# Two pipelined transformer layers: softmax attention with feed-forward, polynomial attention with mixture-of-experts

A Trainium2 kernel in raw Bass, and a series of changes to it. Each change is traced through the code, then its result is given.

The kernel runs eight batch elements through two halves. Half A does a feed-forward step, causal softmax attention and a second feed-forward step; half B does a mixture of experts, causal attention with quadratic weights and a second mixture. `weave` interleaves the steps, so each trip of the loop runs A for element i + 1 beside B for element i. PE fills two rings of PSUM banks, three for A and two for B, and ACT or DVE drains them; `filled`, `act` and `dve` count fills and drains. Pool sets constants, computes the layer-norm scale and applies the causal masks, while SP moves data. The setup work counts seven increments on `setup`, four from Pool and three from DVE, and Pool, ACT, DVE and PE wait for all seven.

## The inputs

The reference program's inputs, by name, type and shape:

~~~text
L0_attn_x: float32 [8, 512, 128]
L0_attn_Wq: float32 [128, 128]
L0_attn_Wk: float32 [128, 128]
L0_attn_Wv: float32 [128, 128]
L0_attn_Wo: float32 [128, 128]
L0_attn_gamma: float32 [128]
L0_attn_beta: float32 [128]
L0_ffn_U1: float32 [128, 32]
L0_ffn_V1: float32 [32, 512]
L0_ffn_b1: float32 [512]
L0_ffn_U2: float32 [512, 32]
L0_ffn_V2: float32 [32, 128]
L0_ffn_b2: float32 [128]
L1_attn_Wq: float32 [256, 128]
L1_attn_Wk: float32 [256, 128]
L1_attn_Wv: float32 [1024, 128]
L1_attn_Wo: float32 [128, 1024]
L1_ffn_router_w: float32 [8, 128]
L1_ffn_router_bias: float32 [8]
L1_ffn_sw1: float32 [128, 256]
L1_ffn_sw3: float32 [128, 256]
L1_ffn_sw2: float32 [256, 128]
L1_ffn_ew1: float32 [8, 128, 128]
L1_ffn_ew2: float32 [8, 128, 128]
~~~

## The kernel

This version passes the check below. Parts that the changes do not touch are left out, as marked.

~~~python
from contextlib import ExitStack
from types import SimpleNamespace
import numpy as np
import concourse.bass as bass
from concourse import mybir
F32 = mybir.dt.float32
F16 = mybir.dt.float16
BF16 = mybir.dt.bfloat16
U32 = mybir.dt.uint32
ALU = mybir.AluOpType
ACT = mybir.ActivationFunctionType
AX = mybir.AxisListType
B, S, D = 8, 512, 128
P = 128
NT = S // P
LN_EPS = 1e-5
F0, R0 = 512, 32
NF = F0 // P
H0, HD0 = 16, 8
GH = 4
NG = H0 // GH
VC = 32
OFF_ROW = 96
OFF_UNIT = 64.0
H1, FEAT, HD1 = 16, 16, 64
NPAIR = H1 // 2
TAYLOR_EPS = 1e-12
HS, HR, NE = 256, 128, 8
NS = HS // P
GATE_EPS = 1e-9
MASKED = -1e30
WIDTH = [S - P * kt for kt in range(NT)]
def segment(kt, head, heads):
    if kt == 0:
        return head * S
    if kt == 1:
        return (heads + head) * S
    if kt == 3:
        return (heads + head) * S + WIDTH[1]
    return 2 * heads * S + head * WIDTH[2]
def units_of(heads):
    return ([[(0, h)] for h in range(heads)] + [[(1, h), (3, h)] for h in range(heads)]
            + [[(2, h), (2, h + 1)] for h in range(0, heads, 2)])
UNITS0, UNITS1 = units_of(GH), units_of(2)
COLS0, COLS1 = len(UNITS0) * S, len(UNITS1) * S
ORDER_A = (["load", "ffn0 0", "qkv0", "max 0", "max 1", "shift 0", "max 2", "shift 1", "exp 0", "max 3",
            "shift 2", "exp 1", "pv0 0", "shift 3", "exp 2", "turn 0", "pv0 1", "exp 3", "turn 1", "pv0 2",
            "turn 2", "pv0 3", "turn 3", "out0", "ffn0 1"])
ORDER_B = (["take", "moe 0", "qkv1", "sq 0", "sq 1", "pv1 0"]
# ... lines 50 to 75 left out
                + [(f"v{t}{c}", ("act", "dve")[c]) for t in range(NT) for c in range(2)])
    if name == "sq":
        return [(f"u{u}", "act") for u in range(len(UNITS1))]
    if name == "out1":
        return [("y", "dve")]
    return []
def ring_table(order, banks):
    table, drained = {}, {"act": 0, "dve": 0}
    listed = [(step, u, e) for step in order for u, e in ring_uses(step)]
    for n, (step, u, e) in enumerate(listed):
        drained[e] += 1
        before = table[listed[n - banks][:2]] if n >= banks else None
        table[step, u] = SimpleNamespace(n=n + 1, bank=n % banks, engine=e, count=drained[e],
                                         before=before)
    return table, SimpleNamespace(filled=len(listed), **drained)
def weave(a, b):
    cost = {"load": 0, "ffn0": 7, "qkv0": 4, "max": 3, "shift": .3, "exp": 2.3, "pv0": 2.3, "turn": .3,
            "out0": 2, "take": 0, "moe": 19, "qkv1": 11, "sq": 1.1, "pv1": 4.4, "out1": 7, "store": 0}
    def stamped(order, half):
        total = sum(cost[s.split()[0]] for s in order)
        at, out = 0.0, []
        for s in order:
            out.append((at / total, half, s))
            at += cost[s.split()[0]]
        return out
    return [(h, s) for _, h, s in sorted(stamped(a, "A") + stamped(b, "B"), key=lambda x: x[0])]
def bcast(ap, n):
    return bass.AP(ap.tensor, ap.offset, [list(x) for x in ap.ap[:-1]] + [[0, n]])
class Chain:
    def __init__(self, eng, sem, per):
        self.eng, self.sem, self.per, self.n, self.it = eng, sem, per, 0, 0
    def start(self, it):
        self.it, self.n = it, 0
    def then(self, ins, apart=None):
        self.n += 1
        ins.then_inc(self.sem, 1)
        self.eng.wait_ge(self.sem, self.it * self.per + self.n)
        if apart is not None:
            apart()
    def end(self):
        assert self.n == self.per, (self.n, self.per)
def build_program(nc, x, w, cst, out):
    ctx = ExitStack()
    with ctx:
        def sb(name, shape, dt=F32):
            return ctx.enter_context(nc.sbuf_tensor(name, shape, dt))
        def sem(name):
            return ctx.enter_context(nc.semaphore(name))
        banks = [ctx.enter_context(nc.psum_tensor(f"bank{i}", [P, S], F32)) for i in range(8)]
        ringA, accA = banks[0:3], banks[3]
        ringB, numB, denB = banks[4:6], banks[6], banks[7]
        TA, PERA = ring_table(ORDER_A, len(ringA))
        TB, PERB = ring_table(ORDER_B, len(ringB))
        ident = sb("ident", [P, P])
        identb = sb("identb", [P, P], BF16)
        negmask = sb("negmask", [P, P], BF16)
        headmask = sb("headmask", [P, GH])
        pairmask = sb("pairmask", [P, 2])
        iota8 = sb("iota8", [P, NT, NE])
        ones = sb("ones", [P, HD1])
        neghalf = sb("neghalf", [P, NT])
        epsilon = sb("epsilon", [P, NT])
        spare_dve = sb("spare_dve", [1, 1])
        w1 = sb("w1", [P, F0])
        w2 = sb("w2", [P, NF, D])
        b1 = sb("b1", [P, NF]); b2h = sb("b2h", [P, NT, D])
        wq0 = sb("wq0", [P, D]); wk0 = sb("wk0", [P, D]); wv0 = sb("wv0", [P, D]); wo0 = sb("wo0", [P, D])
        gb = sb("gb", [P, 2])
        wq1 = sb("wq1", [P, H1 * FEAT]); wk1 = sb("wk1", [P, H1 * FEAT]); wv1 = sb("wv1", [P, H1 * HD1])
        wo1 = sb("wo1", [P, NPAIR, D])
        rw = sb("rw", [P, NE]); rbias = sb("rbias", [P, NT, NE])
        sw1 = sb("sw1", [P, HS]); sw3 = sb("sw3", [P, HS]); sw2 = sb("sw2", [P, NS, D])
        ew1 = sb("ew1", [P, NE, HR]); ew2 = sb("ew2", [P, NE, D])
        def half(h):
            return SimpleNamespace(
                x=sb(f"x{h}", [P, NT, D]), ln=sb(f"ln{h}", [P, NT, D]), lnT=sb(f"lnT{h}", [P, S]),
                stats=sb(f"stats{h}", [P, NT, 6]), mv=sb(f"mv{h}", [P, NT, 2]), rstd=sb(f"rstd{h}", [P, NT]),
                vare=sb(f"vare{h}", [P, NT]), vare_ready=sem(f"vare_ready{h}"),
                spare=sb(f"spare{h}", [1, 1]), carried=sem(f"carried{h}"),
                filled=sem(f"filled{h}"), act=sem(f"drained_act{h}"), dve=sem(f"drained_dve{h}"),
                mv_ready=sem(f"mv_ready{h}"), rstd_ready=sem(f"rstd_ready{h}"), ln_ready=sem(f"ln_ready{h}"),
                hi_ready=sem(f"hi_ready{h}"), x_ready=sem(f"x_ready{h}"), dve_step=sem(f"dve_step{h}"))
        A, Bh = half("A"), half("B")
        A.ring, Bh.ring, A.T, Bh.T, A.per, Bh.per = ringA, ringB, TA, TB, PERA, PERB
        A.lns, Bh.lns = 4, 3
        A.carriers, Bh.carriers = 3 * NG, NPAIR
        A.name, Bh.name = "A", "B"
        probs = sb("probs", [P, 2, COLS0])
        hid0 = probs[:, 1, 0:NF * S].rearrange("p (f s) -> p f s", f=NF)
        p16 = probs[:, 0, :].bitcast(F16)
        q0h, q0l, k0h, k0l = (p16[:, i * S:(i + 1) * S] for i in range(4))
        kall = p16[:, 4 * S:(4 + NG) * S].rearrange("p (g s) -> p g s", g=NG)
        qmax = sb("qmax", [P, NG, S], F16)
        qexp = sb("qexp", [P, NG, S], F16)
        kpad0 = sb("kpad0", [P, H0, S], F16)
        vaug = sb("vaug", [P, NT, H0, VC])
        bmax = sb("bmax", [P, len(UNITS0) * NT])
        rmax = sb("rmax", [P, NT, H0])
# ... lines 174 to 190 left out
        idx = sb("idx", [P, NT, 8], U32); idf = sb("idf", [P, NT, 2])
        oh = sb("oh", [P, 2, NT, NE]); pick = sb("pick", [P, NT, NE]); ssel = sb("ssel", [P, NT, NE])
        den = sb("den", [P, NT, 1]); dsafe = sb("dsafe", [P, NT, 1]); half_if = sb("half_if", [P, NT, 1])
        rdn = sb("rdn", [P, NT, 1]); rsc = sb("rsc", [P, NT, 1]); flat = sb("flat", [P, NT, 1])
        gsc = sb("gsc", [P, NT, NE]); gfl = sb("gfl", [P, NT, NE]); comb = sb("comb", [P, NT, NE])
        acc = Bh.ln
        q1a = sb("q1a", [96, NPAIR, S], F16)
        kpad1 = sb("kpad1", [96, H1, S], F16)
        v1 = sb("v1", [P, NT, H1 * HD1])
        res = sb("res", [P, NT, D])
        w_ready = sem("w_ready"); setup = sem("setup"); negb_ready = sem("negb_ready")
        offset_rows = sem("offset_rows")
        lowrank = sem("lowrank"); lowrank_copied = sem("lowrank_copied"); vaug_zeroed = sem("vaug_zeroed")
        qk0_laid = sem("qk0_laid"); qk1_laid = sem("qk1_laid")
        kpad0_ready = sem("kpad0_ready"); kpad1_ready = sem("kpad1_ready")
        rmax_ready = sem("rmax_ready"); offs_ready = sem("offs_ready")
        offs_laid = [sem(f"offs_laid{g}") for g in range(NG)]
        masked0 = sem("masked0"); pv0_done = sem("pv0_done"); oT_ready = sem("oT_ready")
        mid_taken = sem("mid_taken")
        gate_ready = sem("gate_ready"); hsh_ready = sem("hsh_ready")
        moe_out = sem("moe_out"); moe_added = sem("moe_added")
        plus1 = sem("plus1"); masked1 = sem("masked1"); pv1_done = sem("pv1_done"); y_ready = sem("y_ready")
        res_free = sem("res_free")
        NW = len(w)
        DVE_A, DVE_B = 10, 45
        QK0_DMAS, QK1_DMAS = 9 * NG, 6 * NPAIR
        order_loop = weave(ORDER_A, ORDER_B)
        def steps(fns, it_of, order):
            for h, step in order:
                name, _, n = step.partition(" ")
                if name in fns:
                    fns[name](it_of[h], int(n or 0), step)
        def run(eng, fns, start=None, end=None):
            def part(it_of, order):
                if start:
                    start(it_of)
                steps(fns, it_of, order)
                if end:
                    end(it_of)
            part({"A": 0}, [("A", s) for s in ORDER_A])
            with eng.Fori(0, B - 1) as i:
                part({"A": i + 1, "B": i}, order_loop)
            part({"B": B - 1}, [("B", s) for s in ORDER_B])
        def fill(pe, h, it, step, unit):
            u = h.T[step, unit]
            if u.before:
                s = {"act": h.act, "dve": h.dve}[u.before.engine]
                pe.wait_ge(s, it * (h.per.act if u.before.engine == "act" else h.per.dve) + u.before.count)
            return h.ring[u.bank]
        def full(eng, h, it, step, unit):
            u = h.T[step, unit]
            eng.wait_ge(h.filled, it * h.per.filled + u.n)
            return h.ring[u.bank]
        def drained(h, it, step, unit):
            u = h.T[step, unit]
            return it * (h.per.act if u.engine == "act" else h.per.dve) + u.count
        block = ctx.enter_context(nc.Block())
        @block.sync
        def _(sp):
            for dst, src in ((ident[:], cst["ident"]), (negf, cst["negmask"]), (headmask[:], cst["headmask"]),
                             (pairmask[:], cst["pairmask"]), (iota8[:], cst["iota8"])):
                sp.dma_start(dst, src).then_inc(w_ready, 16)
            tiles = dict(U1T=U1T, V1=V1, U2T=U2T, V2=V2, b1=b1[:], b2=b2h[:], wq0=wq0[:], wk0=wk0[:], wv0=wv0[:], wo0=wo0[:],
                         gb=gb[:], wq1=wq1[:], wk1=wk1[:], wv1=wv1[:], wo1=wo1[:], rw=rw[:], rbias=rbias[:], sw1=sw1[:], sw3=sw3[:],
                         sw2=sw2[:], ew1=ew1[:], ew2=ew2[:])
            for name, src in w.items():
                sp.dma_start(tiles[name], src).then_inc(w_ready, 16)
            def load(it, _n, step):
                if not isinstance(it, int):
                    sp.wait_ge(A.dve, drained(A, it, "ffn0 1", "down") - A.per.dve)
                sp.dma_start(A.x[:, :, :], x[bass.ds(it, 1), :, :].rearrange("a (t p) d -> p (a t) d", p=P))\
                  .then_inc(A.x_ready, 16)
            def qkv0(it, _n, step):
                sp.wait_ge(A.dve, drained(A, it, step, "k"))
                for g in range(NG):
                    rows = slice(32 * g, 32 * g + 32)
                    for dst, parts in ((qmax, (q0h, q0h, q0l)), (qexp, (q0h, q0h, q0l)),
                                       (kall, (k0h, k0l, k0h))):
                        for a, part in enumerate(parts):
                            sp.dma_start(dst[32 * a:32 * a + 32, g, :], part[rows, :]).then_inc(qk0_laid, 16)
            def shift(it, g, step):
                sp.wait_ge(A.act, drained(A, it, step, "mT"))
                sp.dma_start(qexp[OFF_ROW:OFF_ROW + GH, g, :], offs[:, g, :]).then_inc(offs_laid[g], 16)
            def qkv1(it, _n, step):
                sp.wait_ge(Bh.dve, drained(Bh, it, step, "k1"))
                for p in range(NPAIR):
                    t, rows = p // 4, slice(32 * (p % 4), 32 * (p % 4) + 32)
                    for dst, parts in ((q1a, (q1h, q1h, q1l)), (k1a, (k1h, k1l, k1h))):
                        for a, part in enumerate(parts):
                            sp.dma_start(dst[32 * a:32 * a + 32, p, :], part[rows, t, :]).then_inc(qk1_laid, 16)
            def store(it, _n, step):
                sp.wait_ge(moe_added, (it * 2 + 2) * (NE + 1))
                sp.dma_start(out[bass.ds(it, 1), :, :].rearrange("a (t p) d -> p (a t) d", p=P), res[:, :, :])\
                  .then_inc(res_free, 16)
            run(sp, dict(load=load, qkv0=qkv0, shift=shift, qkv1=qkv1, store=store))
            sp.wait_ge(res_free, 16 * (B + 1))
        @block.gpsimd
        def _(pool):
            pool.memset(vaug[:, :, :, :], 0.0).then_inc(vaug_zeroed, 1)
            pool.wait_ge(vaug_zeroed, 1)
            pool.memset(vaug[:, :, :, HD0:HD0 + 1], 1.0).then_inc(setup, 1)
            pool.memset(neghalf[:, :], -0.5).then_inc(setup, 1)
            pool.memset(epsilon[:, :], LN_EPS).then_inc(setup, 1)
            pool.memset(ones[:, :], 1.0).then_inc(setup, 1)
            pool.wait_ge(setup, 7)
            for h in (A, Bh):
                pool.tensor_tensor(h.spare[:, :], neghalf[0:1, 0:1], neghalf[0:1, 0:1], ALU.add).then_inc(h.carried, 1)
            def ln_scale(h, it, k):
                pool.wait_ge(h.mv_ready, it * h.lns + k + 1)
                pool.tensor_tensor(h.vare[:, :], h.mv[:, :, 1], epsilon[:, :], ALU.add).then_inc(h.vare_ready, 1)
                pool.wait_ge(h.vare_ready, it * h.lns + k + 1)
                pool.tensor_tensor(h.rstd[:, :], h.vare[:, :], neghalf[:, :], ALU.pow).then_inc(h.rstd_ready, 1)
            def wait_apart(h, it, n, sem, value):
                pool.wait_ge(h.carried, it * h.carriers + n + 1)
                pool.wait_ge(sem, value)
                pool.tensor_tensor(h.spare[:, :], neghalf[0:1, 0:1], neghalf[0:1, 0:1], ALU.add).then_inc(h.carried, 1)
            def mask(buf, heads, kt):
                step = {0: S, 1: S, 3: S, 2: WIDTH[2]}[kt]
                s0 = segment(kt, 0, heads)
                v = bass.AP(buf.tensor, buf.offset + s0, [list(buf.ap[0]), [step, heads], [1, P]])
                return pool.affine_select(out=v, in_=v, compare_op=ALU.is_ge, fill=0.0, base=0,
                                          pattern=[[0, heads], [1, P]], channel_multiplier=-1)
            def exp(it, g, step):
                for kt, last in ((0, GH - 1), (1, 2 * GH - 1), (3, None), (2, len(UNITS0) - 1)):
                    if last is not None:
                        wait_apart(A, it, g * 3 + (0, 1, 2, 1)[kt], A.act, drained(A, it, step, f"u{last}"))
                    mask(probs[:, g % 2, :], GH, kt).then_inc(masked0, 1)
            def sq(it, p, step):
                wait_apart(Bh, it, p, plus1, it * NPAIR + p + 1)
                for kt in (0, 1, 3, 2):
                    mask(wts[:, p % 2, :], 2, kt).then_inc(masked1, 1)
            run(pool, dict(ffn0=lambda it, n, s: ln_scale(A, it, (0, 3)[n]),
                           qkv0=lambda it, n, s: ln_scale(A, it, 1), out0=lambda it, n, s: ln_scale(A, it, 2),
                           exp=exp, moe=lambda it, n, s: ln_scale(Bh, it, (0, 2)[n]),
                           qkv1=lambda it, n, s: ln_scale(Bh, it, 1), sq=sq))
        @block.scalar
        def _(act):
            act.wait_ge(w_ready, 16 * (NW + 5))
            act.activation(identb[:, :], ident[:, :], ACT.Copy).then_inc(negb_ready, 1)
            act.activation(negmask[:, :], negf[:, :], ACT.Copy).then_inc(negb_ready, 1)
            act.wait_ge(lowrank, 1)
            act.activation(w1[:, :], ringA[0][:, :], ACT.Copy).then_inc(lowrank_copied, 1)
            act.activation(w2[:, :, :].rearrange("p a b -> p (a b)"), ringA[1][:, :], ACT.Copy)\
               .then_inc(lowrank_copied, 1)
            def lnT(h, it, step):
                ps = full(act, h, it, step, "lnT")
                act.activation(h.lnT[:, :], ps[:, :], ACT.Copy).then_inc(h.act, 1)
            def ffn0(it, n, step):
                lnT(A, it, step)
                for f in range(NF):
                    ps = full(act, A, it, step, f"up{f}")
                    act.activation(hid0[:, f, :], ps[:, :], ACT.Gelu_apprx_tanh, bias=b1[:, f:f + 1])\
                       .then_inc(A.act, 1)
            def qkv0(it, n, step):
                lnT(A, it, step)
                ps = full(act, A, it, step, "q")
                act.activation(q0h[:, :], ps[:, :], ACT.Copy).then_inc(A.hi_ready, 1)
                ps = full(act, A, it, step, "k")
                act.activation(k0h[:, :], ps[:, :], ACT.Copy, scale=HD0 ** -0.5).then_inc(A.hi_ready, 1)
                ps = full(act, A, it, step, "v")
                act.wait_ge(setup, 7)
                act.activation(vaug[:, :, :, 0:HD0].rearrange("p t h d -> p (t h) d"),
                               ps[:, :].rearrange("p (a d) -> p a d", d=HD0), ACT.Copy).then_inc(A.act, 1)
            def shift(it, g, step):
                ps = full(act, A, it, step, "mT")
                act.activation(offs[:, g, :], ps[0:GH, :], ACT.Copy, scale=-1.0 / OFF_UNIT).then_inc(A.act, 1)
            def exp(it, g, step):
                if g >= 2:
                    act.wait_ge(pv0_done, it * NG + g - 1)
                for u in range(len(UNITS0)):
                    ps = full(act, A, it, step, f"u{u}")
                    act.activation(probs[:, g % 2, u * S:(u + 1) * S], ps[:, :], ACT.Exp).then_inc(A.act, 1)
            def out0(it, n, step):
                ps = full(act, A, it, step, "lnT")
                act.activation(A.lnT[:, :], ps[:, :], ACT.Identity, bias=gb[:, 1:2], scale=gb[:, 0:1])\
                   .then_inc(A.act, 1)
# ... lines 367 to 379 left out
            def qkv1(it, n, step):
                lnT(Bh, it, step)
                for name, hi in (("q", q1h), ("k", k1h)):
                    for t in range(2):
                        ps = full(act, Bh, it, step, f"{name}{t}")
                        act.activation(hi[:, t, :], ps[:, :], ACT.Copy).then_inc(Bh.hi_ready, 1)
                for t in range(NT):
                    ps = full(act, Bh, it, step, f"v{t}0")
                    act.activation(v1[:, t, 0:S], ps[:, :], ACT.Copy).then_inc(Bh.act, 1)
            def sq(it, p, step):
                if p >= 2:
                    act.wait_ge(pv1_done, it * NPAIR + p - 1)
                for u in range(len(UNITS1)):
                    ps = full(act, Bh, it, step, f"u{u}")
                    act.activation(wts[:, p % 2, u * S:(u + 1) * S], ps[:, :], ACT.Square,
                                   bias=1.0, scale=FEAT ** -0.5).then_inc(Bh.act, 1)
            run(act, dict(ffn0=ffn0, qkv0=qkv0, shift=shift, exp=exp, out0=out0, moe=moe, qkv1=qkv1, sq=sq))
        @block.vector
        def _(dve):
            def carrier():
                dve.memset(spare_dve[:, :], 0.0)
            chA, chB = Chain(dve, A.dve_step, DVE_A), Chain(dve, Bh.dve_step, DVE_B)
            dve.wait_ge(w_ready, 16 * (NW + 5))
            dve.tensor_scalar(b2h[:, :, :], b2h[:, :, :], 0.5, None, ALU.mult).then_inc(setup, 1)
            dve.memset(qmax[OFF_ROW:P, :, :], 0.0).then_inc(setup, 1)
            dve.memset(qexp[OFF_ROW:P, :, :], 0.0).then_inc(setup, 1)
            dve.memset(kpad0[OFF_ROW:P, :, :], OFF_UNIT).then_inc(offset_rows, 1)
            dve.wait_ge(offset_rows, 1)
            for hd in range(H0):
                dve.tensor_scalar(kpad0[OFF_ROW:P, hd, :], kpad0[OFF_ROW:P, hd, :],
                                  headmask[OFF_ROW:P, hd % GH:hd % GH + 1], None, ALU.mult)
            dve.memset(res[:, :, :], 0.0).then_inc(res_free, 16)
            dve.wait_ge(setup, 7)
            def layernorm(h, ch, it, k, src):
                for t in range(NT):
                    last = dve.bn_stats(h.stats[:, t, :], src[:, t, :])
                ch.then(last, carrier)
                for t in range(NT):
                    last = dve.bn_aggr(h.mv[:, t, :], h.stats[:, t, :])
                last.then_inc(h.mv_ready, 1)
                dve.wait_ge(h.rstd_ready, it * h.lns + k + 1)
                for t in range(NT):
                    last = dve.tensor_scalar(h.ln[:, t, :], src[:, t, :], h.mv[:, t, 0:1], h.rstd[:, t:t + 1],
                                             ALU.subtract, ALU.mult)
                last.then_inc(h.ln_ready, 1)
            def ffn0(it, n, step):
                if n == 0:
                    dve.wait_ge(A.x_ready, (it + 1) * 16)
                layernorm(A, chA, it, (0, 3)[n], A.x)
                full(dve, A, it, step, "lnT")
# ... lines 430 to 437 left out
                last.then_inc(A.dve, 1)
                dve.wait_ge(A.dve, drained(A, it, step, "down"))
            def qkv0(it, n, step):
                layernorm(A, chA, it, 1, A.x)
                for i, (name, hi, lo, sc) in enumerate((("q", q0h, q0l, 1.0), ("k", k0h, k0l, HD0 ** -0.5))):
                    ps = full(dve, A, it, step, name)
                    dve.wait_ge(A.hi_ready, it * 2 + i + 1)
                    dve.scalar_tensor_tensor(out=lo[:, :], in0=ps[:, :], scalar=sc, in1=hi[:, :],
                                             op0=ALU.mult, op1=ALU.subtract).then_inc(A.dve, 1)
                dve.wait_ge(qk0_laid, (it + 1) * 16 * QK0_DMAS)
                for hd in range(H0):
                    last = dve.tensor_scalar(kpad0[0:OFF_ROW, hd, :], kall[0:OFF_ROW, hd // GH, :],
                                             headmask[0:OFF_ROW, hd % GH:hd % GH + 1], None, ALU.mult)
                last.then_inc(kpad0_ready, 1)
            def rowmax(it, g, step):
                for u in range(len(UNITS0)):
                    ps = full(dve, A, it, step, f"u{u}")
                    dve.tensor_reduce(bmax[:, u * NT:(u + 1) * NT], ps[:, :].rearrange("p (b k) -> p b k", k=P),
                                      AX.X, ALU.max).then_inc(A.dve, 1)
                dve.wait_ge(A.dve, drained(A, it, step, f"u{len(UNITS0) - 1}"))
                heads = slice(g * GH, (g + 1) * GH)
                wide = bmax[:, 0:GH * NT].rearrange("p (h b) -> p h b", b=NT)
# ... lines 460 to 464 left out
                dve.tensor_reduce(rmax[:, 0, heads], pair[:, :, 3:4], AX.X, ALU.max).then_inc(rmax_ready, 1)
                dve.wait_ge(rmax_ready, it * NG + g + 1)
            def pv0(it, g, step):
                dve.wait_ge(pv0_done, it * NG + g + 1)
                dve.tensor_copy(oT[:, g % 2, :], accA[:, :]).then_inc(oT_ready, 1)
            def turn(it, g, step):
                ps = full(dve, A, it, step, "o")
                v = ps[:, :].rearrange("p (t h c) -> p t h c", t=NT, c=VC)
                chA.then(dve.reciprocal(rden[:, :, :, :], v[:, :, :, HD0:HD0 + 1]))
                dst = attn[:, :, g * GH * HD0:(g + 1) * GH * HD0].rearrange("p t (h c) -> p t h c", c=HD0)
                dve.tensor_tensor(dst, v[:, :, :, 0:HD0], bcast(rden[:, :, :, :], HD0), ALU.mult)\
                   .then_inc(A.dve, 1)
            def out0(it, n, step):
                dve.wait_ge(A.dve, drained(A, it, f"turn {NG - 1}", "o"))
                layernorm(A, chA, it, 2, attn)
                ps = full(dve, A, it, step, "y")
                dve.tensor_tensor(A.x[:, :, :].rearrange("p t d -> p (t d)"), ps[:, :],
                                  A.x[:, :, :].rearrange("p t d -> p (t d)"), ALU.add).then_inc(A.dve, 1)
                dve.wait_ge(A.dve, drained(A, it, step, "y"))
            def take(it, n, step):
                dve.wait_ge(A.dve, drained(A, it, "ffn0 1", "down"))
                dve.tensor_copy(Bh.x[:, :, :], mid[:, :, :]).then_inc(mid_taken, 1)
                dve.wait_ge(mid_taken, it + 1)
# ... lines 488 to 512 left out
            def moe(it, n, step):
                layernorm(Bh, chB, it, (0, 2)[n], Bh.x)
                k = it * 2 + n
                for f in range(NS):
                    ps = full(dve, Bh, it, step, f"gate{f}")
                    dve.wait_ge(gate_ready, k * NS + f + 1)
                    dve.tensor_tensor(sgm[:, f, :], ps[:, :], sgm[:, f, :], ALU.mult).then_inc(Bh.dve, 1)
                    dve.wait_ge(Bh.dve, drained(Bh, it, step, f"gate{f}"))
                    ps = full(dve, Bh, it, step, f"lin{f}")
                    dve.tensor_tensor(hsh[:, f, :], ps[:, :], sgm[:, f, :], ALU.mult).then_inc(Bh.dve, 1)
                dve.wait_ge(Bh.act, drained(Bh, it, step, "router"))
                router(it, n)
                dve.wait_ge(moe_out, k * (NE + 1) + 1)
                dve.scalar_tensor_tensor(out=acc[:, :, :].rearrange("p t d -> p (t d)"), in0=numB[:, :],
                                         scalar=0.5, in1=Bh.x[:, :, :].rearrange("p t d -> p (t d)"),
                                         op0=ALU.mult, op1=ALU.add).then_inc(moe_added, 1)
                for e in range(NE):
                    dve.wait_ge(moe_out, k * (NE + 1) + 2 + e)
# ... lines 531 to 543 left out
            def qkv1(it, n, step):
                layernorm(Bh, chB, it, 1, Bh.x)
                for i, (name, t, hi, lo) in enumerate((("q", 0, q1h, q1l), ("q", 1, q1h, q1l),
                                                       ("k", 0, k1h, k1l), ("k", 1, k1h, k1l))):
                    ps = full(dve, Bh, it, step, f"{name}{t}")
                    dve.wait_ge(Bh.hi_ready, it * 4 + i + 1)
                    dve.tensor_tensor(lo[:, t, :], ps[:, :], hi[:, t, :], ALU.subtract).then_inc(Bh.dve, 1)
                for t in range(NT):
# ... lines 552 to 558 left out
            def sq(it, p, step):
                dve.wait_ge(Bh.act, drained(Bh, it, step, f"u{len(UNITS1) - 1}"))
                dve.tensor_scalar(wts[:, p % 2, :], wts[:, p % 2, :], 1.0, None, ALU.add).then_inc(plus1, 1)
            def pv1(it, p, step):
                dve.wait_ge(pv1_done, it * NPAIR + p + 1)
                chB.then(dve.tensor_scalar(yT[:, p, :], denB[:, :], 2 * TAYLOR_EPS, None, ALU.add))
                chB.then(dve.reciprocal(yT[:, p, :], yT[:, p, :]))
                dve.tensor_tensor(yT[:, p, :], numB[:, :], yT[:, p, :], ALU.mult).then_inc(y_ready, 1)
                dve.wait_ge(y_ready, it * NPAIR + p + 1)
            def out1(it, n, step):
                ps = full(dve, Bh, it, step, "y")
                dve.tensor_tensor(Bh.x[:, :, :].rearrange("p t d -> p (t d)"), ps[:, :],
                                  Bh.x[:, :, :].rearrange("p t d -> p (t d)"), ALU.add).then_inc(Bh.dve, 1)
                dve.wait_ge(Bh.dve, drained(Bh, it, step, "y"))
            def start(it_of):
                for h, ch in (("A", chA), ("B", chB)):
                    if h in it_of:
                        ch.start(it_of[h])
            def end(it_of):
                for h, ch in (("A", chA), ("B", chB)):
                    if h in it_of:
                        ch.end()
            fns = dict(ffn0=ffn0, qkv0=qkv0, pv0=pv0, turn=turn, out0=out0, take=take, moe=moe, qkv1=qkv1,
                       sq=sq, pv1=pv1, out1=out1)
            fns["max"] = rowmax
            run(dve, fns, start, end)
        @block.tensor
        def _(pe):
            mm = nc.tensor.matmul
            pe.wait_ge(w_ready, 16 * (NW + 5))
            mm(ringA[0][:, :], U1T[:, :], V1[:, :], start=True, stop=True)
            for f in range(NF):
                last = mm(ringA[1][:, f * D:(f + 1) * D], U2T[:, f * P:(f + 1) * P], V2[:, :], start=True, stop=True)
            last.then_inc(lowrank, 1)
            pe.wait_ge(lowrank_copied, 2)
            pe.wait_ge(negb_ready, 2)
            pe.wait_ge(setup, 7)
            def layernormT(h, it, k, step):
                pe.wait_ge(h.ln_ready, it * h.lns + k + 1)
                ps = fill(pe, h, it, step, "lnT")
                for t in range(NT):
                    last = nc.tensor.transpose(ps[:, t * P:(t + 1) * P], h.ln[:, t, :], ident[:, :])
                last.then_inc(h.filled, 1)
                pe.wait_ge(h.act, drained(h, it, step, "lnT"))
            def ffn0(it, n, step):
                layernormT(A, it, (0, 3)[n], step)
                for f in range(NF):
                    ps = fill(pe, A, it, step, f"up{f}")
                    mm(ps[:, :], w1[:, f * P:(f + 1) * P], A.lnT[:, :], start=True, stop=True).then_inc(A.filled, 1)
                ps = fill(pe, A, it, step, "down")
                pe.wait_ge(A.act, drained(A, it, step, f"up{NF - 1}"))
                for t in range(NT):
                    for f in range(NF):
                        last = mm(ps[:, t * P:(t + 1) * P], hid0[:, f, t * P:(t + 1) * P], w2[:, f, :],
                                  start=f == 0, stop=f == NF - 1)
                last.then_inc(A.filled, 1)
            def qkv0(it, n, step):
                layernormT(A, it, 1, step)
                for name, wt in (("q", wq0), ("k", wk0)):
                    ps = fill(pe, A, it, step, name)
                    mm(ps[:, :], wt[:, :], A.lnT[:, :], start=True, stop=True).then_inc(A.filled, 1)
                ps = fill(pe, A, it, step, "v")
                for t in range(NT):
                    last = mm(ps[:, t * P:(t + 1) * P], A.lnT[:, t * P:(t + 1) * P], wv0[:, :], start=True, stop=True)
                last.then_inc(A.filled, 1)
            def rowmax(it, g, step):
                if g == 0:
                    pe.wait_ge(kpad0_ready, it + 1)
                for u, parts in enumerate(UNITS0):
                    ps = fill(pe, A, it, step, f"u{u}")
                    for kt, j in parts:
# ... lines 630 to 633 left out
                        last = mm(ps[:, c0 + n_keys - P:c0 + n_keys], identb[:, :], negmask[:, :],
                                  start=False, stop=True)
                    last.then_inc(A.filled, 1)
            def shift(it, g, step):
                pe.wait_ge(rmax_ready, it * NG + g + 1)
                ps = fill(pe, A, it, step, "mT")
                for t in range(NT):
                    last = nc.tensor.transpose(ps[0:GH, t * P:(t + 1) * P], rmax[:, t, g * GH:(g + 1) * GH],
                                               ident[:, :])
                last.then_inc(A.filled, 1)
            def exp(it, g, step):
                pe.wait_ge(offs_laid[g], (it + 1) * 16)
                for u, parts in enumerate(UNITS0):
                    ps = fill(pe, A, it, step, f"u{u}")
                    for kt, j in parts:
                        c0 = segment(kt, j, GH) - u * S
                        last = mm(ps[:, c0:c0 + WIDTH[kt]], kpad0[:, g * GH + j, kt * P:(kt + 1) * P],
                                  qexp[:, g, kt * P:S], start=True, stop=True)
                    last.then_inc(A.filled, 1)
            def pv0(it, g, step):
                if g:
                    pe.wait_ge(oT_ready, it * NG + g)
                for i, kt in enumerate((0, 1, 3, 2)):
                    pe.wait_ge(masked0, it * NG * NT + g * NT + i + 1)
                    for j in range(GH):
                        c0 = segment(kt, j, GH)
                        last = mm(accA[VC * j:VC * j + VC, kt * P:S], vaug[:, kt, g * GH + j, :],
                                  probs[:, g % 2, c0:c0 + WIDTH[kt]], start=kt == 0, stop=kt == 2)
                last.then_inc(pv0_done, 1)
            def turn(it, g, step):
                pe.wait_ge(oT_ready, it * NG + g + 1)
                ps = fill(pe, A, it, step, "o")
                for t in range(NT):
                    last = nc.tensor.transpose(ps[:, t * P:(t + 1) * P], oT[:, g % 2, t * P:(t + 1) * P], ident[:, :])
                last.then_inc(A.filled, 1)
            def out0(it, n, step):
                layernormT(A, it, 2, step)
                ps = fill(pe, A, it, step, "y")
                for t in range(NT):
                    last = mm(ps[:, t * P:(t + 1) * P], A.lnT[:, t * P:(t + 1) * P], wo0[:, :], start=True, stop=True)
                last.then_inc(A.filled, 1)
            def moe(it, n, step):
                layernormT(Bh, it, (0, 2)[n], step)
# ... lines 677 to 686 left out
                def up(e):
                    ps = fill(pe, Bh, it, step, f"e{e}")
                    mm(ps[:, :], ew1[:, e, :], Bh.lnT[:, :], start=True, stop=True).then_inc(Bh.filled, 1)
# ... lines 690 to 707 left out
            def qkv1(it, n, step):
                layernormT(Bh, it, 1, step)
                for name, wt in (("q", wq1), ("k", wk1)):
                    for t in range(2):
                        ps = fill(pe, Bh, it, step, f"{name}{t}")
                        mm(ps[:, :], wt[:, t * P:(t + 1) * P], Bh.lnT[:, :], start=True, stop=True)\
                            .then_inc(Bh.filled, 1)
                for t in range(NT):
                    for c in range(2):
                        ps = fill(pe, Bh, it, step, f"v{t}{c}")
                        mm(ps[:, :], Bh.lnT[:, t * P:(t + 1) * P], wv1[:, c * S:(c + 1) * S], start=True, stop=True)\
                            .then_inc(Bh.filled, 1)
            def sq(it, p, step):
                if p == 0:
                    pe.wait_ge(kpad1_ready, it + 1)
                for u, parts in enumerate(UNITS1):
                    ps = fill(pe, Bh, it, step, f"u{u}")
                    for kt, j in parts:
                        c0 = segment(kt, j, 2) - u * S
                        last = mm(ps[:, c0:c0 + WIDTH[kt]], kpad1[:, 2 * p + j, kt * P:(kt + 1) * P],
                                  q1a[:, p, kt * P:S], start=True, stop=True)
                    last.then_inc(Bh.filled, 1)
            def pv1(it, p, step):
                if p:
                    pe.wait_ge(y_ready, it * NPAIR + p)
                for i, kt in enumerate((0, 1, 3, 2)):
                    pe.wait_ge(masked1, (it * NPAIR + p) * NT + i + 1)
                    for dst in (denB, numB):
                        for j in range(2):
                            c0, hd = segment(kt, j, 2), 2 * p + j
                            lhs = ones[:, :] if dst is denB else v1[:, kt, hd * HD1:(hd + 1) * HD1]
                            last = mm(dst[HD1 * j:HD1 * j + HD1, kt * P:S], lhs,
                                      wts[:, p % 2, c0:c0 + WIDTH[kt]], start=kt == 0, stop=kt == 2)
                last.then_inc(pv1_done, 1)
            def out1(it, n, step):
                pe.wait_ge(y_ready, (it + 1) * NPAIR)
                ps = fill(pe, Bh, it, step, "y")
                for t in range(NT):
                    for p in range(NPAIR):
                        last = mm(ps[:, t * P:(t + 1) * P], yT[:, p, t * P:(t + 1) * P], wo1[:, p, :],
                                  start=p == 0, stop=p == NPAIR - 1)
                last.then_inc(Bh.filled, 1)
# ... lines 750 to 753 left out
def kernel(**inputs):
# ... lines 755 to 783 left out
    def dram(name, array):
        arrays[name] = array
        return nc.dram_tensor(name, array.shape, mybir.dt.from_np(array.dtype), kind="ExternalInput").ap()
# ... lines 787 to 789 left out
    out_ap = nc.dram_tensor("out_dram", (B, S, D), F32, kind="ExternalOutput").ap()
# ... lines 791 to 794 left out
~~~

## The check

Each version is built for the chip and then run in the instruction-level simulator with its race detector on. The run must end, and the outputs must be finite and agree with the reference within bounds. A version can fail by a data race (a PSUM bank conflict among them), a semaphore race, a deadlock, NaN or inf, wrong values, a read of memory that it has not written, or a refusal by the build. The simulator fills memory that was never written with NaN and refuses most reads of bytes that still belong to an earlier tile.

## Change 1, to the kernel above

~~~diff
--- before.py
+++ after.py
@@ -101,6 +101,9 @@
     return [(h, s) for _, h, s in sorted(stamped(a, "A") + stamped(b, "B"), key=lambda x: x[0])]
 def bcast(ap, n):
     return bass.AP(ap.tensor, ap.offset, [list(x) for x in ap.ap[:-1]] + [[0, n]])
+def wait_apart(eng, sem, value, carrier):
+    eng.wait_ge(sem, value)
+    carrier()
 class Chain:
     def __init__(self, eng, sem, per):
         self.eng, self.sem, self.per, self.n, self.it = eng, sem, per, 0, 0
@@ -134,8 +137,7 @@
         iota8 = sb("iota8", [P, NT, NE])
         ones = sb("ones", [P, HD1])
         neghalf = sb("neghalf", [P, NT])
-        epsilon = sb("epsilon", [P, NT])
-        spare_dve = sb("spare_dve", [1, 1])
+        spare_pool = sb("spare_pool", [1, 1]); spare_dve = sb("spare_dve", [1, 1])
         w1 = sb("w1", [P, F0])
         w2 = sb("w2", [P, NF, D])
         b1 = sb("b1", [P, NF]); b2h = sb("b2h", [P, NT, D])
@@ -151,14 +153,12 @@
                 x=sb(f"x{h}", [P, NT, D]), ln=sb(f"ln{h}", [P, NT, D]), lnT=sb(f"lnT{h}", [P, S]),
                 stats=sb(f"stats{h}", [P, NT, 6]), mv=sb(f"mv{h}", [P, NT, 2]), rstd=sb(f"rstd{h}", [P, NT]),
                 vare=sb(f"vare{h}", [P, NT]), vare_ready=sem(f"vare_ready{h}"),
-                spare=sb(f"spare{h}", [1, 1]), carried=sem(f"carried{h}"),
                 filled=sem(f"filled{h}"), act=sem(f"drained_act{h}"), dve=sem(f"drained_dve{h}"),
                 mv_ready=sem(f"mv_ready{h}"), rstd_ready=sem(f"rstd_ready{h}"), ln_ready=sem(f"ln_ready{h}"),
                 hi_ready=sem(f"hi_ready{h}"), x_ready=sem(f"x_ready{h}"), dve_step=sem(f"dve_step{h}"))
         A, Bh = half("A"), half("B")
         A.ring, Bh.ring, A.T, Bh.T, A.per, Bh.per = ringA, ringB, TA, TB, PERA, PERB
         A.lns, Bh.lns = 4, 3
-        A.carriers, Bh.carriers = 3 * NG, NPAIR
         A.name, Bh.name = "A", "B"
         probs = sb("probs", [P, 2, COLS0])
         hid0 = probs[:, 1, 0:NF * S].rearrange("p (f s) -> p f s", f=NF)
@@ -286,24 +286,19 @@
             sp.wait_ge(res_free, 16 * (B + 1))
         @block.gpsimd
         def _(pool):
+            def carrier():
+                pool.tensor_tensor(spare_pool[:, 0:1], neghalf[0:1, 0:1], neghalf[0:1, 0:1], ALU.add)
             pool.memset(vaug[:, :, :, :], 0.0).then_inc(vaug_zeroed, 1)
             pool.wait_ge(vaug_zeroed, 1)
             pool.memset(vaug[:, :, :, HD0:HD0 + 1], 1.0).then_inc(setup, 1)
             pool.memset(neghalf[:, :], -0.5).then_inc(setup, 1)
-            pool.memset(epsilon[:, :], LN_EPS).then_inc(setup, 1)
             pool.memset(ones[:, :], 1.0).then_inc(setup, 1)
-            pool.wait_ge(setup, 7)
-            for h in (A, Bh):
-                pool.tensor_tensor(h.spare[:, :], neghalf[0:1, 0:1], neghalf[0:1, 0:1], ALU.add).then_inc(h.carried, 1)
+            pool.wait_ge(setup, 6)
             def ln_scale(h, it, k):
-                pool.wait_ge(h.mv_ready, it * h.lns + k + 1)
-                pool.tensor_tensor(h.vare[:, :], h.mv[:, :, 1], epsilon[:, :], ALU.add).then_inc(h.vare_ready, 1)
+                wait_apart(pool, h.mv_ready, it * h.lns + k + 1, carrier)
+                pool.tensor_scalar(h.vare[:, :], h.mv[:, :, 1], LN_EPS, None, ALU.add).then_inc(h.vare_ready, 1)
                 pool.wait_ge(h.vare_ready, it * h.lns + k + 1)
                 pool.tensor_tensor(h.rstd[:, :], h.vare[:, :], neghalf[:, :], ALU.pow).then_inc(h.rstd_ready, 1)
-            def wait_apart(h, it, n, sem, value):
-                pool.wait_ge(h.carried, it * h.carriers + n + 1)
-                pool.wait_ge(sem, value)
-                pool.tensor_tensor(h.spare[:, :], neghalf[0:1, 0:1], neghalf[0:1, 0:1], ALU.add).then_inc(h.carried, 1)
             def mask(buf, heads, kt):
                 step = {0: S, 1: S, 3: S, 2: WIDTH[2]}[kt]
                 s0 = segment(kt, 0, heads)
@@ -311,12 +306,11 @@
                 return pool.affine_select(out=v, in_=v, compare_op=ALU.is_ge, fill=0.0, base=0,
                                           pattern=[[0, heads], [1, P]], channel_multiplier=-1)
             def exp(it, g, step):
-                for kt, last in ((0, GH - 1), (1, 2 * GH - 1), (3, None), (2, len(UNITS0) - 1)):
-                    if last is not None:
-                        wait_apart(A, it, g * 3 + (0, 1, 2, 1)[kt], A.act, drained(A, it, step, f"u{last}"))
+                for kt, last in ((0, GH - 1), (1, 2 * GH - 1), (3, 2 * GH - 1), (2, len(UNITS0) - 1)):
+                    wait_apart(pool, A.act, drained(A, it, step, f"u{last}"), carrier)
                     mask(probs[:, g % 2, :], GH, kt).then_inc(masked0, 1)
             def sq(it, p, step):
-                wait_apart(Bh, it, p, plus1, it * NPAIR + p + 1)
+                wait_apart(pool, plus1, it * NPAIR + p + 1, carrier)
                 for kt in (0, 1, 3, 2):
                     mask(wts[:, p % 2, :], 2, kt).then_inc(masked1, 1)
             run(pool, dict(ffn0=lambda it, n, s: ln_scale(A, it, (0, 3)[n]),
@@ -348,7 +342,7 @@
                 ps = full(act, A, it, step, "k")
                 act.activation(k0h[:, :], ps[:, :], ACT.Copy, scale=HD0 ** -0.5).then_inc(A.hi_ready, 1)
                 ps = full(act, A, it, step, "v")
-                act.wait_ge(setup, 7)
+                act.wait_ge(setup, 6)
                 act.activation(vaug[:, :, :, 0:HD0].rearrange("p t h d -> p (t h) d"),
                                ps[:, :].rearrange("p (a d) -> p a d", d=HD0), ACT.Copy).then_inc(A.act, 1)
             def shift(it, g, step):
@@ -409,7 +403,7 @@
                 dve.tensor_scalar(kpad0[OFF_ROW:P, hd, :], kpad0[OFF_ROW:P, hd, :],
                                   headmask[OFF_ROW:P, hd % GH:hd % GH + 1], None, ALU.mult)
             dve.memset(res[:, :, :], 0.0).then_inc(res_free, 16)
-            dve.wait_ge(setup, 7)
+            dve.wait_ge(setup, 6)
             def layernorm(h, ch, it, k, src):
                 for t in range(NT):
                     last = dve.bn_stats(h.stats[:, t, :], src[:, t, :])
@@ -592,7 +586,7 @@
             last.then_inc(lowrank, 1)
             pe.wait_ge(lowrank_copied, 2)
             pe.wait_ge(negb_ready, 2)
-            pe.wait_ge(setup, 7)
+            pe.wait_ge(setup, 6)
             def layernormT(h, it, k, step):
                 pe.wait_ge(h.ln_ready, it * h.lns + k + 1)
                 ps = fill(pe, h, it, step, "lnT")
~~~

The change drops `epsilon` for an immediate, replaces the `carried` chain with a shared `wait_apart` whose uncounted carrier writes `spare_pool`, and lowers the waits on `setup` to six. Two things are to be checked: whether exactly six increments of `setup` cover every buffer its waiters need, and whether successive Pool writes of `spare_pool` are ordered without a semaphore between them.

Pool increments `setup` three times, for the column of ones in `vaug`, `neghalf` and `ones`. DVE increments it three times, for `b2h`, `qmax` and `qexp`. That is six, and all four waits ask for six, so each needs every increment. The zeroing of `vaug` still has `pool.wait_ge(vaug_zeroed, 1)`. The first place holds.

In `ln_scale` the carrier is followed by the write of `vare` and a wait on `vare_ready`, the completion of a Pool instruction behind the carrier. In `exp` nothing does this. At `kt` 0 Pool waits for ACT's `u3`, writes `spare_pool`, and issues a mask that increments `masked0`. At `kt` 1 it waits for ACT's `u7` and writes `spare_pool` again.

Pool never waits on `masked0`. PE waits on it only in `pv0`, and ACT waits on `pv0_done` only when `g >= 2`, so in `exp 0` the drain of `u7` follows nothing from the first carrier. The two writes are unordered, a data race under the check. Both store -1.0 and no printed line reads `spare_pool`, so a chip would not be harmed.

Verdict: it fails with a data race.

Result: the version failed with a data race.

~~~text
RaceCondition: Single-core race (core 0)
WRITE(spare_pool) without proper synchronization with prior op WRITE(spare_pool) which is Pool instruction #16, but this WRITE is only synchronized with Pool instructions through #15.
Prior Instruction I-335 :  PL TensorTensor wait:S[drained_actA]>=13 out=[dt.float32@spare_pool_set:[[1, 1], [1, 1]]] in=[dt.float32@neghalf_set:[[4, 1], [1, 1]], dt.float32@neghalf_set:[[4, 1], [1, 1]]] op=AluOpType.add 
Current Instruction I-338 :  PL TensorTensor wait:S[drained_actA]>=17 out=[dt.float32@spare_pool_set:[[1, 1], [1, 1]]] in=[dt.float32@neghalf_set:[[4, 1], [1, 1]], dt.float32@neghalf_set:[[4, 1], [1, 1]]] op=AluOpType.add 
~~~

## Change 2, to the kernel above

~~~diff
--- before.py
+++ after.py
@@ -409,7 +409,7 @@
                 dve.tensor_scalar(kpad0[OFF_ROW:P, hd, :], kpad0[OFF_ROW:P, hd, :],
                                   headmask[OFF_ROW:P, hd % GH:hd % GH + 1], None, ALU.mult)
             dve.memset(res[:, :, :], 0.0).then_inc(res_free, 16)
-            dve.wait_ge(setup, 7)
+            dve.wait_ge(setup, 6)
             def layernorm(h, ch, it, k, src):
                 for t in range(NT):
                     last = dve.bn_stats(h.stats[:, t, :], src[:, t, :])
@@ -592,7 +592,7 @@
             last.then_inc(lowrank, 1)
             pe.wait_ge(lowrank_copied, 2)
             pe.wait_ge(negb_ready, 2)
-            pe.wait_ge(setup, 7)
+            pe.wait_ge(setup, 6)
             def layernormT(h, it, k, step):
                 pe.wait_ge(h.ln_ready, it * h.lns + k + 1)
                 ps = fill(pe, h, it, step, "lnT")
~~~

The change lowers the wait on `setup` from seven to six on DVE and on PE, leaving the waits on Pool and ACT at seven. Two things are to be checked: whether every PE read of `vaug`, `ones`, `qmax` and `qexp` is still ordered after the memsets of them, and whether DVE's later reads of `b2h` are still ordered after its scaling.

Pool increments `setup` four times, ending with `ones`. DVE increments it three times, for `b2h`, `qmax` and `qexp`. PE's earlier waits, on `w_ready`, `lowrank_copied` and `negb_ready`, depend on none of these. PE's wait for six is therefore met by Pool's four with `b2h` and `qmax`, while `qexp` is pending, or by Pool's first three with all of DVE's, while `ones` is pending.

PE's reads of the four buffers all follow its first wait on `ln_ready`. DVE raises that after `rstd_ready`, which Pool raises after its own `pool.wait_ge(setup, 7)`. The data stay ordered and a chip would not be harmed. The wait itself can pass on two different sets of increments, and the check refuses that as a semaphore race.

The second place is sound. Pool supplies only four increments, so six includes at least two of DVE's. The scaling of `b2h` is the first of DVE's three, and the Trainium skill's "PSUM — Partial Sum Buffer" calls the VectorE queue strict FIFO. DVE's later reads are ordered; the version falls on PE's wait.

Verdict: it fails with a semaphore race.

Result: the version failed with a semaphore race.

~~~text
SemaphoreRace: PE (I-3268) waits for semaphore $123 setup >= 6, which can be met by Pool (I-320) (incremented it to 1), Pool (I-321) (incremented it to 2), Pool (I-322) (incremented it to 3), Pool (I-323) (incremented it to 4), DVE (I-1606) (incremented it to 5), DVE (I-1607) (incremented it to 6) and also by Pool (I-320) (incremented it to 1), Pool (I-321) (incremented it to 2), Pool (I-322) (incremented it to 3), DVE (I-1606) (incremented it to 5), DVE (I-1607) (incremented it to 6), DVE (I-1608) (incremented it to 7): on hardware the wait may pass after either.
~~~

## Change 3, to the kernel above

~~~diff
--- before.py
+++ after.py
@@ -348,7 +348,7 @@
                 ps = full(act, A, it, step, "k")
                 act.activation(k0h[:, :], ps[:, :], ACT.Copy, scale=HD0 ** -0.5).then_inc(A.hi_ready, 1)
                 ps = full(act, A, it, step, "v")
-                act.wait_ge(setup, 7)
+                act.wait_ge(setup, 6)
                 act.activation(vaug[:, :, :, 0:HD0].rearrange("p t h d -> p (t h) d"),
                                ps[:, :].rearrange("p (a d) -> p a d", d=HD0), ACT.Copy).then_inc(A.act, 1)
             def shift(it, g, step):
~~~

The change lowers ACT's wait on `setup` from seven to six, before it copies the values into `vaug` in `qkv0`. Two things are to be checked: whether the zeroing of `vaug` on Pool is ordered before ACT's write to the same bytes, and whether PE's reads of `vaug` in `pv0` are ordered after both ACT's write and the column of ones.

Pool zeroes `vaug`, passes `pool.wait_ge(vaug_zeroed, 1)`, and only then writes the column of ones that counts on `setup`. ACT reaches its lowered wait after `full(act, A, it, step, "v")`, a wait on `A.filled`. PE raises `A.filled` only after its own `pe.wait_ge(setup, 7)`. The increments number seven, four from Pool and three from DVE, so all have arrived before ACT meets the wait for six. No choice of six out of seven is open there, and the zeroing precedes ACT's write.

In `pv0` PE reads `vaug` behind `pe.wait_ge(masked0, it * NG * NT + g * NT + i + 1)`. Pool's first mask of a group waits for `A.act` to reach the count of `u3` in that `exp`. ACT issues the `vaug` copy in `qkv0`, before every `exp` of the trip, and the copy's increment is one of those counted, so it has completed.

The column of ones is at offset `HD0`, outside ACT's `0:HD0`, so ACT never overwrites it. PE's wait for seven covers that memset. Both writers precede PE's read.

Verdict: it passes the check.

Result: the version passed the check.

## Change 4, to the kernel above

~~~diff
--- before.py
+++ after.py
@@ -101,6 +101,9 @@
     return [(h, s) for _, h, s in sorted(stamped(a, "A") + stamped(b, "B"), key=lambda x: x[0])]
 def bcast(ap, n):
     return bass.AP(ap.tensor, ap.offset, [list(x) for x in ap.ap[:-1]] + [[0, n]])
+def wait_apart(eng, sem, value, carrier):
+    eng.wait_ge(sem, value)
+    carrier()
 class Chain:
     def __init__(self, eng, sem, per):
         self.eng, self.sem, self.per, self.n, self.it = eng, sem, per, 0, 0
@@ -134,8 +137,7 @@
         iota8 = sb("iota8", [P, NT, NE])
         ones = sb("ones", [P, HD1])
         neghalf = sb("neghalf", [P, NT])
-        epsilon = sb("epsilon", [P, NT])
-        spare_dve = sb("spare_dve", [1, 1])
+        spare_pool = sb("spare_pool", [1, 1]); spare_dve = sb("spare_dve", [1, 1])
         w1 = sb("w1", [P, F0])
         w2 = sb("w2", [P, NF, D])
         b1 = sb("b1", [P, NF]); b2h = sb("b2h", [P, NT, D])
@@ -151,14 +153,12 @@
                 x=sb(f"x{h}", [P, NT, D]), ln=sb(f"ln{h}", [P, NT, D]), lnT=sb(f"lnT{h}", [P, S]),
                 stats=sb(f"stats{h}", [P, NT, 6]), mv=sb(f"mv{h}", [P, NT, 2]), rstd=sb(f"rstd{h}", [P, NT]),
                 vare=sb(f"vare{h}", [P, NT]), vare_ready=sem(f"vare_ready{h}"),
-                spare=sb(f"spare{h}", [1, 1]), carried=sem(f"carried{h}"),
                 filled=sem(f"filled{h}"), act=sem(f"drained_act{h}"), dve=sem(f"drained_dve{h}"),
                 mv_ready=sem(f"mv_ready{h}"), rstd_ready=sem(f"rstd_ready{h}"), ln_ready=sem(f"ln_ready{h}"),
                 hi_ready=sem(f"hi_ready{h}"), x_ready=sem(f"x_ready{h}"), dve_step=sem(f"dve_step{h}"))
         A, Bh = half("A"), half("B")
         A.ring, Bh.ring, A.T, Bh.T, A.per, Bh.per = ringA, ringB, TA, TB, PERA, PERB
         A.lns, Bh.lns = 4, 3
-        A.carriers, Bh.carriers = 3 * NG, NPAIR
         A.name, Bh.name = "A", "B"
         probs = sb("probs", [P, 2, COLS0])
         hid0 = probs[:, 1, 0:NF * S].rearrange("p (f s) -> p f s", f=NF)
@@ -286,24 +286,18 @@
             sp.wait_ge(res_free, 16 * (B + 1))
         @block.gpsimd
         def _(pool):
-            pool.memset(vaug[:, :, :, :], 0.0).then_inc(vaug_zeroed, 1)
-            pool.wait_ge(vaug_zeroed, 1)
+            def carrier():
+                pool.tensor_tensor(spare_pool[:, 0:1], neghalf[0:1, 0:1], neghalf[0:1, 0:1], ALU.add)
+            pool.memset(vaug[:, :, :, :], 0.0).then_inc(setup, 1)
+            pool.wait_ge(setup, 1)
             pool.memset(vaug[:, :, :, HD0:HD0 + 1], 1.0).then_inc(setup, 1)
             pool.memset(neghalf[:, :], -0.5).then_inc(setup, 1)
-            pool.memset(epsilon[:, :], LN_EPS).then_inc(setup, 1)
             pool.memset(ones[:, :], 1.0).then_inc(setup, 1)
-            pool.wait_ge(setup, 7)
-            for h in (A, Bh):
-                pool.tensor_tensor(h.spare[:, :], neghalf[0:1, 0:1], neghalf[0:1, 0:1], ALU.add).then_inc(h.carried, 1)
             def ln_scale(h, it, k):
-                pool.wait_ge(h.mv_ready, it * h.lns + k + 1)
-                pool.tensor_tensor(h.vare[:, :], h.mv[:, :, 1], epsilon[:, :], ALU.add).then_inc(h.vare_ready, 1)
+                wait_apart(pool, h.mv_ready, it * h.lns + k + 1, carrier)
+                pool.tensor_scalar(h.vare[:, :], h.mv[:, :, 1], LN_EPS, None, ALU.add).then_inc(h.vare_ready, 1)
                 pool.wait_ge(h.vare_ready, it * h.lns + k + 1)
                 pool.tensor_tensor(h.rstd[:, :], h.vare[:, :], neghalf[:, :], ALU.pow).then_inc(h.rstd_ready, 1)
-            def wait_apart(h, it, n, sem, value):
-                pool.wait_ge(h.carried, it * h.carriers + n + 1)
-                pool.wait_ge(sem, value)
-                pool.tensor_tensor(h.spare[:, :], neghalf[0:1, 0:1], neghalf[0:1, 0:1], ALU.add).then_inc(h.carried, 1)
             def mask(buf, heads, kt):
                 step = {0: S, 1: S, 3: S, 2: WIDTH[2]}[kt]
                 s0 = segment(kt, 0, heads)
@@ -311,12 +305,11 @@
                 return pool.affine_select(out=v, in_=v, compare_op=ALU.is_ge, fill=0.0, base=0,
                                           pattern=[[0, heads], [1, P]], channel_multiplier=-1)
             def exp(it, g, step):
-                for kt, last in ((0, GH - 1), (1, 2 * GH - 1), (3, None), (2, len(UNITS0) - 1)):
-                    if last is not None:
-                        wait_apart(A, it, g * 3 + (0, 1, 2, 1)[kt], A.act, drained(A, it, step, f"u{last}"))
+                for kt, last in ((0, GH - 1), (1, 2 * GH - 1), (3, 2 * GH - 1), (2, len(UNITS0) - 1)):
+                    wait_apart(pool, A.act, drained(A, it, step, f"u{last}"), carrier)
                     mask(probs[:, g % 2, :], GH, kt).then_inc(masked0, 1)
             def sq(it, p, step):
-                wait_apart(Bh, it, p, plus1, it * NPAIR + p + 1)
+                wait_apart(pool, plus1, it * NPAIR + p + 1, carrier)
                 for kt in (0, 1, 3, 2):
                     mask(wts[:, p % 2, :], 2, kt).then_inc(masked1, 1)
             run(pool, dict(ffn0=lambda it, n, s: ln_scale(A, it, (0, 3)[n]),
~~~

The change counts the zeroing of `vaug` on `setup` in place of `vaug_zeroed`, drops `epsilon` and Pool's wait for seven, and replaces the `carried` chain with an uncounted carrier. Two things are to be checked: whether the carrier's accesses to `neghalf` and `spare_pool` are ordered after earlier Pool writes, and whether `setup` reaching 1 implies that `vaug` has been zeroed.

The first carrier follows a wait on `mv_ready`, which DVE raises only after `dve.wait_ge(setup, 7)`. Seven is every increment: four from Pool, now including the zeroing of `vaug`, and three from DVE. The read of `neghalf` is ordered. The writes of `spare_pool` are not: in `exp` the carriers at `kt` 0 and 1 wait for ACT's drains of `u3` and `u7`, and in `exp 0` no completion of a Pool instruction from the first carrier onward is awaited before the second. That is a fault, but `exp` runs long after setup.

The other place is met during setup. Pool's zeroing brings one increment, and `pool.wait_ge(setup, 1)` is meant for it. DVE's scaling of `b2h` increments the same semaphore after `w_ready` alone, and nothing orders it after Pool's wait. Either increment can satisfy the wait, which is a semaphore race.

By the Trainium skill's "GPSIMD Engine Reference", a core starts an instruction after finishing its share of the one before. Both memsets give each core the same partitions, so a chip would not be harmed here; the check still refuses the ambiguous wait.

Verdict: it fails with a semaphore race.

Result: the version failed with a semaphore race.

~~~text
SemaphoreRace: DVE (I-1566) increments semaphore 121:setup from 4 to 5 and is not ordered after Pool (I-320)'s wait for it >= 1, which can be met by Pool (I-318) (incremented it to 1) and also by this update: on hardware the wait may pass after either.
~~~
